# A change to a kernel

A Trainium2 kernel in raw Bass. Each change is traced through the code before it is run; then its result is given, and at the end why.

## The inputs

From the reference program:

~~~python
kernel_name = 'mk_macaron_d1_jaxref_r4_24a286'
~~~

The reference program's inputs, by name, type and shape:

~~~text
L0_attn_x: float32 [2, 2048, 256]
L0_attn_Wq: float32 [256, 256]
L0_attn_bq: float32 [256]
L0_attn_Wk: float32 [256, 256]
L0_attn_bk: float32 [256]
L0_attn_Wv: float32 [256, 256]
L0_attn_bv: float32 [256]
L0_attn_Wo: float32 [256, 256]
L0_attn_bo: float32 [256]
L0_ffn_gate_w: float32 [16, 256]
L0_ffn_Wg: float32 [16, 512, 256]
L0_ffn_Wu: float32 [16, 512, 256]
L0_ffn_Wd: float32 [16, 256, 512]
L0_ffn_Ws_g: float32 [512, 256]
L0_ffn_Ws_u: float32 [512, 256]
L0_ffn_Ws_d: float32 [256, 512]
~~~

## The kernel

This version passes the check below. Parts that the changes do not touch are left out, as marked.

~~~python
from contextlib import ExitStack
import numpy as np
B, S, D = 2, 2048, 256
N = B * S
P = 128
NT = N // P
TPB = S // P
NQ = NT // 4
E, F = 16, 512
CAP = S * 2 // E
H, HD = 16, 16
VW = HD + 1
DC = D // P
FC = F // P
ROW = D + E
# ... lines 16 to 21 stand in the diff
        self.sem, self.by, self.base, self.total = sem, by, 0, 0
    def part(self, ins, amount):
        ins.then_inc(self.sem, amount)
        self.total += amount
    def done(self, ins):
        self.part(ins, self.by)
    def bump(self, eng):
        eng.sem_inc(self.sem, self.by)
        self.total += self.by
    def at(self, n):
        return self.sem, self.base + n * self.by
    def wait(self, eng, n):
        if n > 0:
            eng.wait_ge(*self.at(n))
class Steps:
    def __init__(self, sem, names):
        self.sem, self.names, self.K = sem, names, len(names)
        self.at = {n: k for k, n in enumerate(names)}
        assert len(self.at) == self.K
        self.next = 0
    def value(self, name, i, d=0):
        c = self.at[name] + 1 + d * self.K
        return i * self.K + c
    def wait(self, eng, name, i, d=0):
        v = self.value(name, i, d)
        if isinstance(v, int) and v <= 0:
            return
        eng.wait_ge(self.sem, v)
    def done(self, ins, name):
        assert self.names[self.next] == name, (self.names[self.next], name)
        self.next = (self.next + 1) % self.K
        ins.then_inc(self.sem, 1)
    def skip(self, eng, i, names):
        first = self.at[names[0]]
        v = i * self.K + first
        if v > 0:
            eng.wait_ge(self.sem, v)
        for n in names:
            assert self.names[self.next] == n, (self.names[self.next], n)
            self.next = (self.next + 1) % self.K
        eng.sem_inc(self.sem, len(names))
def passes(eng, n, body, tail=1):
    body(0)
    if n > tail + 1:
        with eng.Fori(1, n - tail) as i:
            body(i)
    for i in range(max(1, n - tail), n):
        body(i)
class Program:
    def __init__(self, nc, ins, out):
        import concourse.bass as bass
        from concourse import mybir
        self.nc, self.bass, self.ins, self.out = nc, bass, ins, out
        self.f32, self.f32r = mybir.dt.float32, mybir.dt.float32r
        self.bf16, self.i32 = mybir.dt.bfloat16, mybir.dt.int32
        self.ACT, self.ALU, self.AX = mybir.ActivationFunctionType, mybir.AluOpType, mybir.AxisListType
        def dram(name, shape):
            return nc.dram_tensor(name, shape, self.f32, kind="Internal").ap()
        self.x1 = dram("x_after_ffn1", [N, D])
        self.x2 = dram("x_after_attn", [N, D])
        self.table = dram("token_table", [N, ROW])
        self.qk = [dram(n, [B * H * 2 * HD, S]) for n in ("q_rows", "k_rows")]
        self.shift = dram("shift", [B * H, 2, S])
    def counter(self, name, by=1):
        if name not in self.signals:
            self.signals[name] = Signal(self.own.sem(name), by)
        return self.signals[name]
    def region(self, st, name, size):
        at = self.nc.sbuf_base + -self.nc.sbuf_base % 32
        st.sb(name, [P, size // 4])
        assert self.nc.sbuf_base == at + size
        return lambda n_, shape, dt, off=0: self.nc.alloc_sbuf_tensor_at(
            f"{name}_{n_}_{self.nc.next_id()}", shape, dt, offset=at + off)
    def settle(self, eng):
        eng.sem_inc(self.settled, 1)
    def scope(self):
        st = ExitStack()
        nc = self.nc
        tag = f"{nc.next_id()}_"
        st.sb = lambda name, shape, dt=self.f32: st.enter_context(nc.sbuf_tensor(tag + name, shape, dt))
        st.ps = lambda name, shape, dt=self.f32: st.enter_context(nc.psum_tensor(tag + name, shape, dt))
        st.sem = lambda name: st.enter_context(nc.semaphore(tag + name))
        st.steps = lambda name, names: Steps(st.sem(name), names)
        return st
    def load_stack(self, eng, dst, a, head, sem):
        tab, ds = self.qk[a], self.bass.ds
        for lo, n in ((0, 2 * HD), (2 * HD, HD)) if a == 0 else ((0, HD), (HD, 2 * HD)):
            eng.dma_start(dst[lo:lo + n, :].bitcast(self.f32), tab[ds(head * (2 * HD), n), :]).then_inc(sem, 16)
    def product3(self, pe, out, w_hi, w_lo, x_hi, x_lo, start, stop):
        pe.matmul(out, w_hi, x_hi, start=start, stop=False)
        pe.matmul(out, w_hi, x_lo, start=False, stop=False)
        return pe.matmul(out, w_lo, x_hi, start=False, stop=stop)
    def load_constants(self, st):
        nc, ALU = self.nc, self.ALU
        self.ident = st.sb("ident", [P, P])
        self.tri = st.sb("tri", [P, P], self.bf16)
        self.ones = st.sb("ones", [P, P], self.bf16)
        self.ones32 = st.sb("ones32", [P, P])
        G = P // WQ
        route = st.sb("route", [P, P + G + 8 + 1 + B * E + P])
        self.spread = route[:, 0:P]
        self.own_expert = route[:, P:P + G]
        self.own_column = route[:, P + G:P + G + 8]
        self.place = route[:, P + G + 8:P + G + 9]
        self.pick = route[:, P + G + 9:P + G + 9 + B * E]
        self.same_expert = route[:, P + G + 9 + B * E:]
        self.bits = st.sb("bits", [P, NBITS], self.i32)
        self.powers = st.sb("powers", [P, NBITS])
# ... lines 130 to 145 stand in the diff
                dve.memset(self.ones32[:, :], 1.0)
                dve.memset(self.eps[:, :], EPS)
                dve.memset(self.gate[:, :, :].bitcast(self.f32), 0.0).then_inc(s_cast, 1)
                dve.wait_ge(s_in, 32)
                for k, m in enumerate((self.tri, self.ones)):
                    dve.tensor_copy(m[:, :], raw[:, k * P:(k + 1) * P])
                dve.tensor_copy(self.powers[:, :], self.bits[:, :])
                dve.wait_ge(s_gate, 16)
                dve.wait_ge(s_cast, 1)
                at = 3 * 2 * E
                dve.tensor_copy(self.gate[:, :, at:at + E], gate[:, :, :]).then_inc(s_cast, 1)
                dve.wait_ge(s_cast, 2)
# ... lines 158 to 164 stand in the diff
        KN = 6
        with self.scope() as t, nc.Block() as blk:
            KB = 1024
# ... lines 168 to 178 stand in the diff
            eo = t.sb("eo", [P, 2, 4, D])
            xr = t.sb("xr", [P, 2, 4, ROW])
            wt = t.sb("wt", [P, 2, 4])
            scores = t.sb("scores", [P, 4, B, 4, E])
            rows = t.sb("rows", [P, 4, P])
            idx = t.sb("idx", [P, E, B, CAP // P], self.i32)
            st6, mv = t.sb("st6", [P, 2, 4, 6]), t.sb("mv", [P, 2, 4, 2])
            std, rstd, shift = (t.sb(n_, [P, 2, 4]) for n_ in ("std", "rstd", "shift"))
            mx = t.sb("mx", [P, NT])
            cand, either, drop = (t.sb(n_, [P, 1], self.i32) for n_ in ("cand", "either", "drop"))
            ge, cnt = t.sb("ge", [P, 4 * P], bf16), t.sb("cnt", [P, 1])
            pGU = t.ps("pGU", [P, 4, W])
            pD = t.ps("pD", [P, 2, 2, D])
            pX, pC = t.ps("pX", [P, W]), t.ps("pC", [P, W])
            spare = xr[:, :, :, :].rearrange("p k q w -> p k (q w)")
            lg, dif, ex = (spare[:, k, o:o + NT * E].rearrange("p (t e) -> p t e", e=E)
                           for k, o in ((0, 0), (0, NT * E), (1, 0)))
            lgT = spare[:, 1, NT * E:NT * E + W]
            pL = lambda b: pD[:, b, :, :].rearrange("p r d -> p (r d)")
            by_tile = lambda b: (pX, pC)[b][:, :].rearrange("p (t h e) -> p t e h", h=2, e=E)
            pT = lambda q, c: pGU[:, 2 * (q % 2) + c, :]
            pG, pU = (lambda b: pGU[:, b, :]), (lambda b: pGU[:, 2 + b, :])
            turned = lambda c: (pX, pC)[c][:, :]
            xq = lambda q: xq_all[:, q, :, :]
            xn = lambda q: xn_all[:, q % KN, :, :]
            def weight(k, w, h):
                return wts[k][:, 2 * w + h, :].rearrange("p (c f) -> p c f", c=FC if w == 2 else DC)
            slot = lambda s: 1 if s < J else s % 2
            column = lambda s: s if s < J else s % 2
            sig = self.counter
            s_x = [sig(f"x{q}", 16) for q in range(J)]
            s_raw = [sig(f"raw{w}", 16) for w in range(3)]
            s_stored = [sig(f"stored{k}", 16) for k in range(KN)]
            s_scores = sig("scores_stored", 16 * 4 * B)
            s_res = [sig(f"res{k}", 16) for k in range(2)]
            s_so = [sig(f"shared_out{k}", 16) for k in range(2)]
            s_rows = [sig(f"gathered{k}", 64) for k in range(2)]
            s_sc = [sig(f"scattered{k}", 64) for k in range(2)]
            s_lg, s_lgT = sig("pe_lg"), sig("act_lgT")
            s_LT, s_L, s_turned, s_T, s_G, s_U, s_D, s_tot, s_rpe = (sig("pe_" + n_) for n_ in
                ("LT", "L", "rows", "T", "G", "U", "D", "tot", "route"))
            s_std, s_xn, s_xh, s_ex, s_gelu, s_hh, s_wh, s_tok = (sig("act_" + n_) for n_ in
                ("std", "xn", "xh", "ex", "gelu", "hh", "wh", "tok"))
            s_st6, s_mv, s_rstd, s_shift, s_xl, s_soft, s_rowed, s_mul, s_hl, s_ev, s_wl, s_wt, s_dif, s_cnt, s_v, s_go, s_hot, s_idx = (
                sig("dve_" + n_) for n_ in ("stats", "mv", "rstd", "shift", "xl", "soft", "rows", "mul", "hl", "ev", "wl", "wt",
                                            "dif", "cnt", "route", "go", "hot", "idx"))
            s_wls = sig("pool_wl")
            hooks = [(1, h) for h in "cfg"] + [(s, h) for s in range(2, J + 1) for h in "abcdefg"]
            search = {at: n for n, at in enumerate(hooks[:NBITS])}
            TE = TPB * E
            G = P // WQ
            NG = E // G
            FAR, ROUND = 4096.0, float(3 << 22)
            diag = t.sb("diag", [P, B * E])
            thr, need = t.sb("thr", [P, B, E]), t.sb("need", [P, B, E])
            gt, eq, sel = (t.sb(n_, [P, B, TPB, E], bf16) for n_ in ("gt", "eq", "sel"))
            hi, lo = t.sb("hi", [P, B * TE], bf16), t.sb("lo", [P, B * TE], bf16)
            own = t.sb("own", [P, B, NG, WQ, G])
            found = t.sb("found", [P, B, NG, 2, G])
            best = t.sb("best", [P, 1], self.i32)
            rank, quot = spare[:, 0, 0:B * TE], spare[:, 0, B * TE:2 * B * TE]
            fits = spare[:, 1, 0:B * TE].rearrange("p (b t e) -> p b t e", b=B, e=E)
            mine = spare[:, 1, B * TE:2 * B * TE].rearrange("p (c w g) -> p c w g", w=8, g=G)
            hot_hi = columns_at[0]("hot_hi", [P, TPB * NG, WQ, G], bf16)
            hot_lo = columns_at[0]("hot_lo", [P, WQ, TE], bf16, 8 * KB)
            tok = columns_at[1]("tok", [P, 2, WQ, TE], bf16)
            flat = lambda a_: a_[:, :, :, :].rearrange("p b t e -> p (b t e)")
            by_expert = pC[:, 0:B * E].rearrange("p (b e) -> p b e", e=E)
            p_rank = pC[:, :].rearrange("p (b t e) -> p b t e", b=B, e=E)
            p_tok = pC[:, :].rearrange("p (n c w) -> p n c w", n=NG, c=2)
            linked = [0]
            by_four = lambda a_: a_.rearrange("p (j t) e -> p j t e", t=4)
            def link(v, m):
                linked[0] += 1
                s_v.done(m)
                s_v.wait(v, linked[0])
            def thresholds(v):
                s_go.done(v.tensor_scalar(diag[:, :], self.pick, best[:, :].bitcast(f32), None, ALU.mult))
            def masks(v):
                v.wait_ge(*s_rpe.at(1))
                link(v, v.tensor_copy(thr[:, :, :], by_expert))
                for b in range(B):
                    tb = thr[:, b, :].unsqueeze(1).unsqueeze(1).to_broadcast([P, 4, 4, E])
                    v.tensor_tensor(by_four(gt[:, b, :, :]), scores[:, :, b, :, :], tb, ALU.is_gt)
                    m = v.tensor_tensor(by_four(eq[:, b, :, :]), scores[:, :, b, :, :], tb, ALU.is_equal)
                link(v, m)
                s_go.bump(v)
            def needed(v):
                v.wait_ge(*s_rpe.at(2))
                s_go.done(v.tensor_scalar(need[:, :, :], by_expert, -1.0, float(CAP), ALU.mult, ALU.add))
            def select(v):
                v.wait_ge(*s_rpe.at(3))
                for b in range(B):
                    nb = need[:, b, :].unsqueeze(1).to_broadcast([P, TPB, E])
                    m = v.tensor_tensor(fits[:, b, :, :], p_rank[:, b, :, :], nb, ALU.is_le)
                link(v, m)
                link(v, v.tensor_tensor(flat(fits), flat(fits), flat(eq), ALU.mult))
                link(v, v.tensor_tensor(flat(sel), flat(fits), flat(gt), ALU.add))
                s_go.bump(v)
            def slots(v):
                v.wait_ge(*s_rpe.at(4))
                link(v, v.scalar_tensor_tensor(rank, flat(sel), -FAR, pC[:, :], ALU.mult, ALU.add))
                link(v, v.tensor_scalar(rank, rank, FAR - 1.0, None, ALU.add))
                link(v, v.tensor_scalar(quot, rank, 1.0 / WQ, 0.5 / WQ - 0.5, ALU.mult, ALU.add))
            def digits(v):
                link(v, v.tensor_scalar(quot, quot, ROUND, None, ALU.add))
                link(v, v.tensor_scalar(quot, quot, ROUND, None, ALU.subtract))
# ... lines 286 to 305 left out
                cols = own[:, b, :, :, :].rearrange("p n w g -> p (n w) g")
                link(v, v.tensor_tensor(cols, cols, self.own_expert.unsqueeze(1).to_broadcast([P, NG * WQ, G]), ALU.mult))
                if b == B - 1:
                    s_go.bump(v)
            def rows_of(v):
                v.wait_ge(*s_rpe.at(7))
                link(v, v.tensor_tensor(mine, pC[:, :].rearrange("p (c w g) -> p c w g", w=8, g=G),
                                        self.own_column.unsqueeze(1).unsqueeze(3).to_broadcast([P, B * NG * 2, 8, G]), ALU.mult))
                link(v, v.tensor_reduce(found[:, :, :, :, :].rearrange("p b n h g -> p (b n h) g"),
                                        mine.rearrange("p c w g -> p c g w"), AX.X, ALU.add))
                for b in range(B):
                    m = v.tensor_scalar(idx[:, :, b, :].rearrange("p (n g) h -> p n h g", g=G), found[:, b, :, :, :],
                                        float(b * S), None, ALU.add)
                s_idx.done(m)
            def times_tile(a, b, quarter):
                a.wait_ge(*s_hot.at(b + 1))
                s_rpe.wait(a, 4 + b)
                for tt in range(quarter * TPB // 4, (quarter + 1) * TPB // 4):
                    cols = slice(tt * E, (tt + 1) * E)
                    m = a.activation(tok[:, 1, :, cols], hot_lo[:, :, cols], ACT.Copy, scale=float(tt))
                s_tok.done(m)
            def spread_thresholds(t_):
                t_.wait_ge(*s_go.at(1))
                s_rpe.done(t_.matmul(pC[:, 0:B * E], self.ones32[:, :], diag[:, :], start=True, stop=True))
            def counts(t_):
                t_.wait_ge(*s_go.at(2))
                for tt in range(TPB):
                    m = t_.matmul(by_expert, self.ones[:, :], gt[:, :, tt, :], start=tt == 0, stop=tt == TPB - 1)
                s_rpe.done(m)
            def ranks(t_, mask, go):
                s_go.wait(t_, go)
                t_.matmul(pC[:, :], self.tri[:, :], flat(mask), start=True, stop=False)
                for tt in range(TPB - 1):
                    m = t_.matmul(p_rank[:, :, tt + 1:, :], self.ones[:, :],
                                  mask[:, :, tt, :].unsqueeze(2).to_broadcast([P, B, TPB - 1 - tt, E]),
                                  start=False, stop=tt == TPB - 2)
                s_rpe.done(m)
            def tokens_of(t_, b):
                s_go.wait(t_, 5 + b)
                t_.wait_ge(*s_tok.at(4 * (b + 1)))
                for g in range(NG):
                    for tt in range(TPB):
                        c0 = tt * E + g * G
                        m = t_.matmul(pC[:, g * 2 * WQ * G:(g + 1) * 2 * WQ * G].rearrange("p (c w g) -> p c w g", c=2, g=G),
                                      hot_hi[:, tt * NG + g, :, :].rearrange("p w g -> p (w g)"), tok[:, :, :, c0:c0 + G],
                                      start=tt == 0, stop=tt == TPB - 1)
                s_rpe.done(m)
            def spread_rows(t_):
                t_.wait_ge(*s_go.at(7))
                s_rpe.done(t_.matmul(pC[:, :], self.spread, own[:, :, :, :, :].rearrange("p b n w g -> p (b n w g)"),
                                     start=True, stop=True))
            R = J - 2
            route_dve = {(R - 1, "g"): [thresholds], (R, "a"): [masks], (R, "b"): [needed], (R, "d"): [select], (R, "e"): [slots],
                         (R, "f"): [digits], (R, "g"): [lambda v: low_digit(v, 0)],
                         (R + 1, "a"): [lambda v: high_digit(v, 0)],
                         (R + 1, "f"): [lambda v: columns_of(v, 0), lambda v: low_digit(v, 1)],
                         (R + 1, "g"): [lambda v: high_digit(v, 1)],
                         (R + 2, "f"): [lambda v: columns_of(v, 1)], (R + 3, "a"): [rows_of]}
            route_act = {(R + 1, 0): [lambda a: times_tile(a, 0, 0), lambda a: times_tile(a, 0, 1)],
                         (R + 1, 1): [lambda a: times_tile(a, 0, 2)], (R + 1, 2): [lambda a: times_tile(a, 0, 3)],
                         (R + 2, 0): [lambda a: times_tile(a, 1, 0), lambda a: times_tile(a, 1, 1)],
                         (R + 2, 1): [lambda a: times_tile(a, 1, 2)], (R + 2, 2): [lambda a: times_tile(a, 1, 3)]}
            route_pe = {(R - 1, "g"): [spread_thresholds], (R, "a"): [counts], (R, "b"): [lambda t_: ranks(t_, eq, 3)],
                        (R, "d"): [lambda t_: ranks(t_, sel, 4)], (R + 1, "e"): [lambda t_: tokens_of(t_, 0)],
                        (R + 2, "g"): [lambda t_: tokens_of(t_, 1)], (R + 2, "d"): [spread_rows]}
            quads = lambda a_: a_.rearrange("(q t p) d -> q p t d", t=4, p=P)
            tv, xv, ov = quads(self.table[:, 0:D]), quads(x), quads(out)
            shared_src = [self.ins[n_].rearrange("(c p) f -> p c f", p=P) for n_ in ("WsgT", "WsuT", "WsdT")]
            expert_src = [self.ins[n_].rearrange("e (c p) f -> e p c f", p=P) for n_ in ("WgT", "WuT", "WdT")]
            def split_hi(a, k, w):
                s_wh.done(a.activation(weight(k, w, 0), raw[w][:, :, :], ACT.Copy))
            def split_lo(eng, k, w, by):
                by.done(eng.tensor_tensor(weight(k, w, 1), raw[w][:, :, :], weight(k, w, 0).bitcast(f32), ALU.subtract))
            @blk.sync
            def _(sp):
                def load_x(q):
                    s_x[q].done(sp.dma_start(xq(q), xv[q]))
                def load_weight(e, w):
                    s_wl.wait(sp, 3 * (e - 1) + w + 1)
                    s_raw[w].done(sp.dma_start(raw[w][:, :, :], expert_src[w][e]))
# ... lines 386 to 393 stand in the diff
                    load_x(q)
                load_residual(0)
                load_residual(1)
                for w in range(3):
                    sp.wait_ge(*s_wls.at(w + 1))
                    s_raw[w].done(sp.dma_start(raw[w][:, :, :], expert_src[w][0]))
                sp.wait_ge(*s_soft.at(B))
                with nc.allow_non_contiguous_dma(reason="64-byte rows"):
                    for b in range(B):
                        for j in range(4):
                            s_scores.part(sp.dma_start(self.table[:, D:ROW].rearrange("(b j t p) e -> b j p t e", b=B, t=4, p=P)[b][j],
                                                       scores[:, j, b, :, :]), 16)
                load_residual(2)
                load_residual(3)
                for w in range(3):
                    load_weight(1, w)
                for d in range(4, J):
                    load_residual(d)
                for e in range(2, E):
                    for w in range(3):
                        load_weight(e, w)
            @blk.tensor
            def _(t_):
                def turn_x(q):
                    t_.wait_ge(*s_xn.at(q + 1))
                    s_xh.wait(t_, 2 * (q - 1))
                    s_xl.wait(t_, 2 * (q - 1))
                    for j in range(4):
                        for c in range(DC):
                            m = t_.transpose(pT(q, c)[:, j * P:(j + 1) * P], xn(q)[:, j, c * P:(c + 1) * P], self.ident[:, :])
                    s_LT.done(m)
                def logits(q):
                    t_.wait_ge(*s_xl.at(2 * (q + 1)))
                    b, r = q // 4, q % 4
                    for c in range(DC):
                        for h in range(2):
                            m = t_.matmul(pL(b), self.gate[:, c, (3 - r) * 2 * E:(3 - r) * 2 * E + P], XT[h][:, q, c, :],
                                          start=(r, c, h) == (0, 0, 0), stop=(r, c, h) == (3, DC - 1, 1))
                    s_L.done(m)
                def turn_logits(b):
                    t_.wait_ge(*s_lgT.at(b + 1))
                    for j in range(4):
                        m = t_.transpose((pX, pC)[b][:, j * P:(j + 1) * P], lgT[:, j * P:(j + 1) * P], self.ident[:, :])
                    s_lg.done(m)
                def side(s, h):
                    if h == "l":
                        turn_logits(1)
                    if (s, h) in search:
                        s_cnt.wait(t_, search[s, h] + 1)
                        s_tot.done(t_.matmul(pC[:, 0:1], self.same_expert[:, :], cnt[:, :], start=True, stop=True))
                    for step in route_pe.get((s, h), []):
                        step(t_)
                def gu(s, f, hook={}):
                    i = s - 1
                    n, k, col = 4 * i + f, slot(i), column(i)
                    if f == 0:
                        s_xl.wait(t_, 2 * max(i + 1, J))
                        if i < J:
                            t_.wait_ge(*s_wls.at(2))
                        else:
                            s_wl.wait(t_, 3 * (i - J) + 2)
                    for w, (ps, user, by) in enumerate(((pG, s_gelu, s_G), (pU, s_mul, s_U))):
                        user.wait(t_, n - 1)
                        for c in range(DC):
                            cols = slice(f * P, (f + 1) * P)
                            m = self.product3(t_, ps(f % 2), weight(k, w, 0)[:, c, cols], weight(k, w, 1)[:, c, cols],
                                              XT[0][:, col, c, :], XT[1][:, col, c, :], c == 0, c == DC - 1)
                            if c == DC - 1:
                                by.done(m)
                            if (w, c) in hook:
                                side(s, hook[w, c])
                def down(s, h, hook={}):
                    d = s - 2
                    k = slot(d)
                    if h == 0:
                        t_.wait_ge(*s_hl.at(4 * (d + 1)))
                        if d < J:
                            t_.wait_ge(*s_wls.at(3))
                        else:
                            s_wl.wait(t_, 3 * (d - J) + 3)
# ... lines 474 to 535 left out
            def _(a):
# ... lines 537 to 540 left out
                def normalize(q):
# ... lines 542 to 545 left out
                    for j in range(4):
                        m = a.activation(xn(q)[:, j, :], xq(q)[:, j, :], ACT.Identity, bias=shift[:, q % 2, j:j + 1],
# ... lines 548 to 626 left out
            def _(v):
                def statistics(q):
                    v.wait_ge(*s_x[q].at(1))
                    s_mv.wait(v, q - 1)
                    for j in range(4):
                        m = v.bn_stats(st6[:, q % 2, j, :], xq(q)[:, j, :])
# ... lines 633 to 722 left out
                def gate_weights(item):
                    s_ev.wait(v, 2 * (item - 1))
                    col = xr[:, item % 2, :, :].rearrange("p q w -> p w q")[:, D + item - J:D + item - J + 1, :]
# ... lines 726 to 857 left out
    def projections(self, st, x):
        nc, ALU, ACT, bass, AX = self.nc, self.ALU, self.ACT, self.bass, self.AX
        f32, f32r, bf16, sig = self.f32, self.f32r, self.bf16, self.counter
        J, W, KS = NQ, 4 * P, 3
        with self.scope() as t, nc.Block() as blk:
            w = [t.sb(f"w{h}", [P, DC, 3 * D], f32r) for h in range(2)]
            raw = t.sb("raw", [P, DC, 3 * D])
# ... lines 865 to 867 left out
            xq = t.sb("xq", [P, 3, 4, D])
            xn = t.sb("xn", [P, 2, 4, D])
# ... lines 870 to 880 left out
            pV = t.ps("pV", [P, 2, 2, D])
# ... lines 882 to 892 left out
            def _(sp):
                def load(q):
                    s_xn.wait(sp, q - 2)
                    s_x[q % 3].done(sp.dma_start(xq[:, q % 3, :, :], xv[q]))
# ... lines 897 to 906 left out
                s_w.done(sp.dma_start(raw[:, :, 0:2 * D], self.ins["WqkT"].rearrange("(c p) f -> p c f", p=P)))
                s_w.done(sp.dma_start(raw[:, :, 2 * D:], self.ins["WvT"].rearrange("(c p) f -> p c f", p=P)))
                load(1)
                s_c.done(sp.dma_start(bias[:, :], self.ins["b_rows"]))
                s_c.done(sp.dma_start(trig[:, :, :], self.ins["c_rope"]))
# ... lines 912 to 926 left out
            def _(t_):
# ... lines 928 to 944 left out
                def values(q):
                    for r in range(2):
                        s_ve.wait(t_, 2 * (q - 1) + r + 1)
                        for j in range(2):
                            tok = slice((2 * r + j) * P, (2 * r + j + 1) * P)
                            for c in range(DC):
                                m = self.product3(t_, pV[:, r, j, :], xT[0][:, q % 2, c, tok], xT[1][:, q % 2, c, tok],
                                                  w[0][:, c, 2 * D:], w[1][:, c, 2 * D:], c == 0, c == DC - 1)
# ... lines 953 to 978 left out
            def _(a):
# ... lines 980 to 983 left out
                def normalize(q):
                    a.wait_ge(*s_shift.at(q + 1))
                    s_T.wait(a, 2 * (q - 1))
                    for j in range(4):
                        m = a.activation(xn[:, q % 2, j, :], xq[:, q % 3, j, :], ACT.Identity, bias=shift[:, q % 2, j:j + 1],
# ... lines 989 to 1036 left out
            def _(v):
                def statistics(q):
                    s_x[q % 3].wait(v, q // 3 + 1)
                    s_mv.wait(v, q - 1)
                    for j in range(4):
                        m = v.bn_stats(st6[:, q % 2, j, :], xq[:, q % 3, j, :])
# ... lines 1043 to 1236 left out
        k, pair, at = g % 2, hh // 2, 64 * (hh % 2) + 3 * HD
        head = g * 4 + hh
        self.s_ld[k][pair].part(sp.dma_start(self.sq[at:at + 2, k, pair, :].bitcast(self.f32), self.shift[head]), 16)
    def attention(self, x, out):
        nc, ALU, ACT, bass = self.nc, self.ALU, self.ACT, self.bass
        f32, f32r, sig = self.f32, self.f32r, self.counter
# ... lines 1243 to 1247 left out
        with self.scope() as t, nc.Block() as blk:
# ... lines 1249 to 1252 left out
            yb = self.rows_at("yb", [P, NT, D], f32)
            raw = t.sb("raw", [P, DC, D])
            wo = [t.sb(f"wo{h}", [P, DC, D], f32r) for h in range(2)]
            bias = t.sb("bias", [P, 2, D])
            yT = [t.sb(f"yT{h}", [P, DC, 512], f32r) for h in range(2)]
            xq, ob = t.sb("xq", [P, 2, 4, D]), t.sb("ob", [P, 2, 4, D])
# ... lines 1259 to 1280 left out
            assert len(side) == 42
# ... lines 1282 to 1299 left out
            def _(sp):
                def residual(m):
                    if m >= 2:
                        s_free.wait(sp, place[m - 2, "B", 3] + 1)
                    s_xin[m % 2].done(sp.dma_start(xq[:, m % 2, :, :], quads(x)[m]))
# ... lines 1305 to 1313 left out
                s_w.done(sp.dma_start(raw[:, :, :], self.ins["WoT"].rearrange("(c p) f -> p c f", p=P)))
                for k in range(2):
                    s_b.done(sp.dma_start(bias[:, k, :], self.ins["b_qkvo"][0:1, (2 + k) * D:(3 + k) * D].partition_broadcast(P)))
# ... lines 1317 to 1336 left out
            def _(t_):
# ... lines 1338 to 1370 left out
                def project(m_, kind, r):
# ... lines 1372 to 1376 left out
                    else:
                        t_.wait_ge(*s_wh.at(2))
                        t_.wait_ge(*s_yT.at(2 * (2 * m_ + 2)))
                        for c in range(DC):
                            m = self.product3(t_, pT[:, 0:D], yT[0][:, c, r * P:(r + 1) * P], yT[1][:, c, r * P:(r + 1) * P],
# ... lines 1382 to 1420 left out
            def _(v):
                def copy(n):
                    j = number[n]
                    v.wait_ge(*s_O.at(n + 1))
                    if j >= 2:
                        s_side.wait(v, place["T", last[j - 2]] + 1)
                    s_copy.done(v.tensor_copy(oT[:, j % 2, :], pO[:, :]))
                def heads_of(n):
                    j, (g, qb, kt) = number[n], work[n]
                    if j == 0:
                        for k in range(3):
                            self.s_rows[k].wait(v, (2 * NQ - k + 2) // 3)
                    v.wait_ge(*s_side.at(place["T", n] + 1))
                    heads = pT[:, :].rearrange("p (t h w) -> p t h w", t=4, w=32)
                    s_rs.done(v.reciprocal(rs[:, j % 2, :, :], heads[:, :, :, HD]))
                    v.wait_ge(*s_rs.at(j + 1))
                    at = (g % GB) * GH * HD
                    mine = yb[:, (g // GB) * TPB + 4 * qb:(g // GB) * TPB + 4 * qb + 4, at:at + GH * HD]
                    by_head = mine.rearrange("p t (h w) -> p t h w", w=HD)
                    s_free.done(v.tensor_tensor(by_head, heads[:, :, :, 0:HD],
                                                rs[:, j % 2, :, :].unsqueeze(3).to_broadcast([P, 4, GH, HD]), ALU.mult))
                    v.wait_ge(*s_free.at(place["T", n] + 1))
                    v.wait_ge(*s_b.at(2))
                    s_y.done(v.tensor_tensor(mine, mine, bias[:, 0, at:at + GH * HD].unsqueeze(1).to_broadcast([P, 4, GH * HD]), ALU.add))
                def split(m, c):
                    v.wait_ge(*s_side.at(place[m, "A", c] + 1))
                    if m >= 1:
                        s_side.wait(v, place[m - 1, "B", 3] + 1)
                    s_yT.done(v.tensor_copy(yT[0][:, c, :], pT[:, :]))
                    v.wait_ge(*s_yT.at(2 * (2 * m + c) + 1))
                    s_yT.done(v.tensor_tensor(yT[1][:, c, :], pT[:, :], yT[0][:, c, :].bitcast(f32), ALU.subtract))
                    v.wait_ge(*s_yT.at(2 * (2 * m + c) + 2))
                    s_free.bump(v)
                def with_bias(m):
                    s_xin[m % 2].wait(v, m // 2 + 1)
                    s_xb.done(v.tensor_tensor(xq[:, m % 2, :, :], xq[:, m % 2, :, :],
                                              bias[:, 1, :].unsqueeze(1).to_broadcast([P, 4, D]), ALU.add))
                def add(m, j):
                    if j == 0:
                        v.wait_ge(*s_xb.at(m + 1))
                        s_out[m % 2].wait(v, m // 2)
                    v.wait_ge(*s_side.at(place[m, "B", j] + 1))
                    s_free.done(v.tensor_tensor(ob[:, m % 2, j, :], pT[:, 0:D], xq[:, m % 2, j, :], ALU.add))
                def project(m, kind, r):
                    if kind == "A":
                        if r == 0:
                            with_bias(m)
                        split(m, r)
                    else:
                        add(m, r)
                v.wait_ge(*s_w.at(1))
                s_wh.done(v.tensor_copy(wo[0][:, :, :], raw[:, :, :]))
                v.wait_ge(*s_wh.at(1))
                s_wh.done(v.tensor_tensor(wo[1][:, :, :], raw[:, :, :], wo[0][:, :, :].bitcast(f32), ALU.subtract))
                for n in range(NS + 3):
                    if n - 1 in number:
                        copy(n - 1)
                    if n in side:
                        project(*side[n])
                    if n - 3 in number:
                        heads_of(n - 3)
                for piece in pieces:
                    project(7, *piece)
    def attn(self, x, out):
        sig = self.counter
        with self.scope() as st:
            self.unsafe = st.sb("unsafe", [1, 1], self.i32)
            self.sq_at, self.sk_at = (self.region(st, n_, 32 * 1024) for n_ in ("sq", "sk"))
            self.sq = self.sq_at("rows", [P, 2, 2, S], self.f32r)
            self.sk = self.sk_at("rows", [P, 2, 2, S], self.f32r)
            self.s_clear = sig("pool_clear")
            self.vres = st.sb("vres", [P, NT, H * VW + 16])
            self.rows_at = self.region(st, "rows", 32 * 1024)
            self.s_rows = [sig(f"rows_stored{k}", 64) for k in range(3)]
            self.s_ld = [[sig(f"loaded{k}{pair}", 16 * 10) for pair in range(2)] for k in range(2)]
            self.projections(st, x)
            self.exact_shift()
            self.attention(x, out)
def build(nc, ins, out):
    prog = Program(nc, ins, out)
# ... lines 1501 to 1507 stand in the diff
    a = {k: np.asarray(v) for k, v in inputs.items()}
    p = np.arange(P)
    same = (p[:, None] % E == p[None, :] % E) & (p[:, None] // (P // B) == p[None, :] // (P // B))
    masks = np.concatenate([p[:, None] <= p[None, :], np.ones((P, P))], 1).astype(np.float32)
    be = np.arange(B * E)
    pick = p[:, None] == ((be // E) * (P // B) + be % E)[None, :]
    route = np.concatenate([p[:, None] // 8 == p[None, :] // 8, p[:, None] % 8 == np.arange(P // WQ)[None, :],
                            p[:, None] % 8 == np.arange(8)[None, :], p[:, None], pick, same], 1).astype(np.float32)
    theta = (np.float32(1.0) / np.power(np.float32(10000.0), np.arange(0, HD, 2, dtype=np.float32) / np.float32(HD))).astype(np.float32)
    ang = (np.arange(1, S + 1, dtype=np.float32)[:, None] * theta[None, :]).astype(np.float64)
    rope = np.stack([np.cos(ang), np.sin(ang)]).astype(np.float32)
    HF = HD // 2
    by_half = lambda w: w.reshape(H, 2, HF, -1).transpose(1, 0, 2, 3).reshape(D, -1)
    t = lambda w: np.ascontiguousarray(w.T)
    te = lambda w: np.ascontiguousarray(np.transpose(w, (0, 2, 1)))
    return {
        "x": a["L0_attn_x"].reshape(N, D),
        "WqkT": np.ascontiguousarray(np.concatenate([by_half(a["L0_attn_Wq"]), by_half(a["L0_attn_Wk"])], 0).T),
        "b_rows": np.ascontiguousarray(np.concatenate([by_half(a["L0_attn_bq"]), by_half(a["L0_attn_bk"])]).reshape(4, P).T),
        "WvT": t(a["L0_attn_Wv"]), "WoT": t(a["L0_attn_Wo"]),
        "b_qkvo": np.concatenate([a["L0_attn_bq"], a["L0_attn_bk"], a["L0_attn_bv"], a["L0_attn_bo"]]).reshape(1, 4 * D),
        "gate_wT": t(a["L0_ffn_gate_w"]),
        "WgT": te(a["L0_ffn_Wg"]), "WuT": te(a["L0_ffn_Wu"]), "WdT": te(a["L0_ffn_Wd"]),
        "WsgT": t(a["L0_ffn_Ws_g"]), "WsuT": t(a["L0_ffn_Ws_u"]), "WsdT": t(a["L0_ffn_Ws_d"]),
        "c_ident": np.eye(P, dtype=np.float32),
        "c_masks": masks, "c_route": route,
        "c_bits": np.ascontiguousarray(np.broadcast_to(1 << np.arange(NBITS - 1, -1, -1), (P, NBITS))).astype(np.int32),
        "c_rope": np.ascontiguousarray(np.tile(rope.transpose(2, 0, 1), (H, 1, 1))),
    }
def kernel(**inputs):
    import concourse.bacc as bacc
    from concourse import mybir
    from concourse.bass_utils import run_bass_kernel_spmd
    nc = bacc.Bacc("TRN2", target_bir_lowering=False, num_devices=1)
    arrays = layout(inputs)
    ins = {n: nc.dram_tensor(n, a.shape, mybir.dt.from_np(a.dtype), kind="ExternalInput").ap()
           for n, a in arrays.items()}
    out = nc.dram_tensor("out", [N, D], mybir.dt.float32, kind="ExternalOutput").ap()
    build(nc, ins, out)
    r = run_bass_kernel_spmd(nc, [arrays], core_ids=[0])
    return r.results[0]["out"].reshape(B, S, D)
~~~

## The check

Each version is built for the chip and then run in the instruction-level simulator with its race detector on. The run must end, and the outputs must be finite and agree with the reference within bounds. A version can fail by a data race, a semaphore race, a deadlock, NaN or inf, wrong values, a read of memory that it has not written, or a refusal by the build. The simulator fills memory that was never written with NaN and refuses most reads of bytes that still belong to an earlier tile. The race detector takes semaphore waits and drains, with what follows from them, as order. Queue order serves between TensorE's matmuls and transposes, except in the row-tile case below; on another engine it does not order a compute instruction's write after an earlier compute instruction's read, whatever the distance. It also counts as data races, when nothing orders them, two engines on one PSUM bank and 32-partition quadrant, reads included; two matmuls from different row tiles of one tiling mode into one bank and quadrant; and two Pool instructions in which different Q7 cores both read or both write the same 16 partitions, the cores being counted from each operand's start partition. A wait on an engine's compute instruction covers its earlier compute instructions. Most reads of SBUF or PSUM bytes last written under another tensor's name are refused, padding included.

## Change 1, to the kernel above

~~~diff
--- before.py
+++ after.py
@@ -16,6 +16,8 @@
 WQ = 16
 EPS = 1e-5
 SAFE_NORMS = 14000.0
+XQ_AT = 112 * 1024
+EARLY = 2
 NBITS = 30
 class Signal:
     def __init__(self, sem, by):
@@ -130,16 +132,24 @@
         self.gate = st.sb("gate", [P, DC, 7 * 2 * E], self.f32r)
         self.eps = st.sb("eps", [P, 1])
         self.settled = st.sem("settled")
+        at = nc.sbuf_base + -nc.sbuf_base % 32 + XQ_AT
+        first_x = nc.alloc_sbuf_tensor_at("first_x", [P, EARLY, 4, D], self.f32, offset=at)
+        self.x_at = at
         with self.scope() as t, nc.Block() as blk:
             raw, gate = t.sb("raw", [P, 2 * P]), t.sb("gate_raw", [P, DC, E])
             s_in, s_id, s_gate, s_cast = t.sem("in"), t.sem("ident"), t.sem("gate_in"), t.sem("cast")
             @blk.sync
             def _(sp):
+                def load_x(q):
+                    self.counter(f"x{q}", 16).done(sp.dma_start(first_x[:, q, :, :], self.ins["x"].rearrange("(q t p) d -> q p t d", t=4, p=P)[q]))
+                load_x(0)
                 sp.dma_start(self.ident[:, :], self.ins["c_ident"]).then_inc(s_id, 16)
                 sp.dma_start(raw[:, :], self.ins["c_masks"]).then_inc(s_in, 16)
                 sp.dma_start(self.bits[:, :], self.ins["c_bits"]).then_inc(s_in, 16)
                 sp.dma_start(gate[:, :, :], self.ins["gate_wT"].rearrange("(c p) e -> p c e", p=P)).then_inc(s_gate, 16)
                 sp.dma_start(route[:, :], self.ins["c_route"]).then_inc(s_id, 16)
+                for q in range(1, EARLY):
+                    load_x(q)
                 sp.wait_ge(s_id, 32)
             @blk.vector
             def _(dve):
@@ -158,7 +168,7 @@
                 dve.tensor_tensor(self.gate[:, :, at + E:at + 2 * E], gate[:, :, :], self.gate[:, :, at:at + E].bitcast(self.f32),
                                   ALU.subtract).then_inc(s_cast, 1)
                 dve.wait_ge(s_cast, 3)
-    def ffn(self, x, out):
+    def ffn(self, x, out, first=0):
         nc, ALU, ACT, AX, bass = self.nc, self.ALU, self.ACT, self.AX, self.bass
         f32, f32r, bf16 = self.f32, self.f32r, self.bf16
         J, NI, W = NQ, NQ + E, 4 * P
@@ -168,11 +178,13 @@
             region = lambda name, size: self.region(t, name, size)
             columns_at = [region(f"columns{h}", 32 * KB) for h in range(2)]
             weights_at = [region(f"weights{k}", 24 * KB) for k in range(2)]
+            hidden_base = nc.sbuf_base + -nc.sbuf_base % 32
             hidden_at = region("hidden", 32 * KB)
             XT = [columns_at[h]("XT", [P, J, DC, W], f32r) for h in range(2)]
             wts = [weights_at[k]("wts", [P, 6, DC * F], f32r) for k in range(2)]
             xn_all = weights_at[0]("xn", [P, KN, 4, D], f32)
             hT = [hidden_at(f"hT{h}", [P, 2, FC, W], f32r, 16 * KB * h) for h in range(2)]
+            assert first == 0 or self.x_at == hidden_base
             xq_all = hidden_at("xq", [P, J, 4, D], f32)
             raw = [t.sb("raw_g", [P, DC, F]), t.sb("raw_u", [P, DC, F]), t.sb("raw_d", [P, FC, D])]
             gl, hf = t.sb("gl", [P, 2, W]), t.sb("hf", [P, 2, W])
@@ -386,8 +398,8 @@
                 def load_residual(d):
                     s_so[d % 2].wait(sp, d // 2)
                     s_res[d % 2].done(sp.dma_start(eo[:, d % 2, :, :], xv[d]))
-                load_x(0)
-                load_x(1)
+                for q in range(first, 2):
+                    load_x(q)
                 for w in range(3):
                     s_raw[w].done(sp.dma_start(raw[w][:, :, :], shared_src[w]))
                 for q in range(2, J):
@@ -1501,7 +1513,7 @@
     with prog.scope() as st:
         prog.own, prog.signals = st, {}
         prog.load_constants(st)
-        prog.ffn(ins["x"], prog.x1)
+        prog.ffn(ins["x"], prog.x1, first=EARLY)
         prog.attn(prog.x1, prog.x2)
         prog.ffn(prog.x2, out)
 def layout(inputs):
~~~

### Trace

1. The hunks in order.
- Constants: `XQ_AT = 112 * 1024`, `EARLY = 2`.
- `load_constants`: a new SBUF tensor `first_x`, shape `[P, 2, 4, D]` fp32, placed by `alloc_sbuf_tensor_at` at the aligned base plus `XQ_AT`; `self.x_at` keeps the address. Two new SP DMAs fill `first_x[:, 0]` and `first_x[:, 1]` from `ins["x"]` and increment the counters `x0` and `x1` by 16.
- `ffn` gains the argument `first=0`.
- `hidden_base` is computed before the region `hidden`, and an assert compares it with `self.x_at`.
- The sync program of `ffn`: `load_x(0)`, `load_x(1)` become `for q in range(first, 2)`; touches `xq_all`, `s_x[0]`, `s_x[1]`.
- `build`: the first `ffn` call passes `first=EARLY`; the second keeps 0.

2. The address. Does the assert hold? Let A be `nc.sbuf_base` rounded up to 32 after `self.eps` is allocated; `st.sem("settled")` takes no SBUF. Then `x_at = A + 114688`. The inner scope with `raw` and `gate_raw` closes before `ffn`, which opens a scope from the same base. The first allocations shown in `ffn` are two regions of 32 KB and two of 24 KB: 32768 × 2 + 24576 × 2 = 114688 bytes. `region` asserts `self.nc.sbuf_base == at + size`, so each region starts at the aligned base and has no slack. All sizes are multiples of 32, so `hidden_base = A + 114688`. The printed kernel shows `region = lambda ...` directly after `KB = 1024`, with no allocation between. The two values agree and the assert lets the build go on. In the second call `first == 0` short-circuits it.

3. Extent and overlap in `load_constants`. `first_x` takes 2 × 4 × 256 × 4 = 8192 bytes per partition, from A + 114688 to A + 122880, far below the 224 KiB of a partition. The inner scope's `raw` is 256 × 4 = 1024 bytes and `gate_raw` is 2 × 16 × 4 = 128 bytes, both just above A. They lie over 110 KiB below `first_x`, so the constant loads and the new loads write disjoint bytes. `xq_all = hidden_at("xq", [P, J, 4, D], f32)` with J = NQ = 8 spans 32768 bytes from `hidden_base`, 4096 per quad; `xq(0)` is bytes 0 to 4095 and `xq(1)` is 4096 to 8191. These coincide byte for byte with `first_x[:, 0]` and `first_x[:, 1]`.

4. The new DMAs as operands. The source is `ins["x"]` rearranged as `"(q t p) d -> q p t d"`, the same expression as `quads`; index `[q]` gives `[128, 4, 256]`, matching `first_x[:, q, :, :]`. Both sides are fp32, so no cast is asked of the SP queue. Partitions come from dim 0 on the SBUF side, and the last dim is a contiguous run of 1024 bytes. Each DMA increments its own semaphore by 16. The data is the data `xv[q]` would have brought, since the first call is `prog.ffn(ins["x"], ...)`.

5. The counters. Is `self.signals` there when `counter` is called? `build` sets `prog.own, prog.signals = st, {}` before `prog.load_constants(st)`, so `x0` and `x1` are created on the outer scope and outlive both blocks. In `ffn`, `sig(f"x{q}", 16)` finds the names present and returns the same `Signal` objects, with `total` 16 each. The reader waits `v.wait_ge(*s_x[q].at(1))`, which is `base + 16`. `Signal.__init__` sets `base` to 0. The printed lines of `ffn` show no update of `base`; the place where it is advanced between phases is left out. With base 0 in the first call the wait is for 16, and each of `x0`, `x1` gets exactly one increment of 16 before the second call, as before the change. In the second call `range(0, 2)` issues both loads again, so the totals reach 32 as they did. No two DMAs in flight share one of these semaphores.

6. Order of the early write against its readers. The end of the constants block has `sp.wait_ge(s_id, 32)`, whose count is made by `ident` and `route` only. The Trainium skill, DMA: Bandwidth & Descriptors, states that completion is not first-in first-out per issuing engine, so the trace does not rely on this wait for the two x loads. The order comes from `x0` and `x1`. `statistics(q)` on VectorE waits on `s_x[q]` at 16 before `bn_stats(..., xq(q)[:, j, :])`, for q = 0 and q = 1 alike. `normalize(q)` reads `xq(q)` with `shift` as bias; its waits are left out and are untouched by the diff. The later writes to these bytes through `hT` follow the same chain as before. The first read is ordered after the write by `v.wait_ge(*s_x[q].at(1))`.

7. What went with the removed lines. In the first call `range(2, 2)` is empty. The printed `load_x` of `ffn` is the single line `s_x[q].done(sp.dma_start(xq(q), xv[q]))` and holds no wait, so no wait disappears. The loop `for q in range(2, J)` still loads quads 2 to 7 under `xq`, bytes 8192 to 32767 of the region, which do not touch `first_x`.

8. The names. Who writes the bytes of `xq(0)` under the name that reads them? The writer is the tensor named `"first_x"`. The reader is made by `region`'s lambda, which calls `alloc_sbuf_tensor_at(f"{name}_{n_}_{self.nc.next_id()}", ...)`, giving a name of the form `hidden_xq_<id>`. These are two tensors at one address. Before the change `dma_start(xq(q), xv[q])` wrote quads 0 and 1 under `hidden_xq_<id>`. After it, in the first call, that DMA runs only for q = 2 to 7. Could another line write `xq(0)` under its own name first? The printed uses of `xq(q)` are the DMA, `bn_stats` and the activation, and the last two read it. The diff adds no alias, copy or handing-over between `first_x` and `xq_all`: `first_x` is a local of `load_constants`, and only its address `self.x_at` is passed on. So `statistics(0)` passes its wait at 16, skips `s_mv.wait(v, -1)` as n is not positive, and at j = 0 reads bytes 0 to 1023 of the region through `hidden_xq_<id>`, bytes last written under `first_x`. The check refuses most reads of bytes last written under another tensor's name. This happens on every schedule, and quad 1 would meet the same refusal.

9. Weighing. The build should go through: the assert's two sides both come to A + 114688, and the new DMAs are legal. Semaphore counts are unchanged per phase, and the wait on `x0` orders the write before the read, so neither a deadlock nor a race is shown by the printed lines. The values in those bytes are right. The one certain fault is the read in `bn_stats` of `xq(0)` under a name that never wrote it, among the first VectorE instructions of the first `ffn`. The forecast is a refusal of that read as memory still holding another tensor's data.

Verdict before the run: it reads memory that it has not written, or goes out of bounds (chance of passing: 7 in 100).

### Result

The version read memory that it had not written, or went out of bounds.

~~~text
RuntimeError: Attempt to read data for sbuf tensor hidden_xq_107_108 (id: 30) accessed memory that's potentially conflicting with
  - first_x_50 (line 136, 
~~~

## Trying a fix

Step 8 found this fault: the refused reader `hidden_xq_107_108` is `xq_all`, and `first_x_50` (line 136, where the message is cut) is the early writer. A repair must read quads below `first` through `first_x`; the one `xq` lambda serves both printed readers.

~~~diff
--- before.py
+++ after.py
@@ -135,5 +135,5 @@
         at = nc.sbuf_base + -nc.sbuf_base % 32 + XQ_AT
         first_x = nc.alloc_sbuf_tensor_at("first_x", [P, EARLY, 4, D], self.f32, offset=at)
-        self.x_at = at
+        self.x_at, self.first_x = at, first_x
         with self.scope() as t, nc.Block() as blk:
             raw, gate = t.sb("raw", [P, 2 * P]), t.sb("gate_raw", [P, DC, E])
@@ -212,5 +212,5 @@
             pG, pU = (lambda b: pGU[:, b, :]), (lambda b: pGU[:, 2 + b, :])
             turned = lambda c: (pX, pC)[c][:, :]
-            xq = lambda q: xq_all[:, q, :, :]
+            xq = lambda q: self.first_x[:, q, :, :] if q < first else xq_all[:, q, :, :]
             xn = lambda q: xn_all[:, q % KN, :, :]
             def weight(k, w, h):
~~~

In the first call quads 0 and 1 are written and read as `first_x`, and quads 2 to 7 as `xq_all`; the second call has `first == 0` and keeps `xq_all` throughout. Addresses, counts and space do not change. The refused read suggests that the wait at 16 had passed. The remaining risk is a left-out line that reads `xq_all` directly, or a second fault that the refusal hid; neither looks likely. Chance of passing: 88 in 100.

The patched version passed the check.

The run confirms that the early loads pass once quads below `first` are read through `first_x`; no chip ran it. The patch only quiets the check: addresses, waits and data stay as they were, and no part of the change is given up. "A repair must read quads below `first` through `first_x`" is too strong: one tensor of J quads, allocated in `load_constants` and used as `xq_all`, would also give one name.

## Why change 1 failed

The rule comes from the check as stated: most reads of bytes last written under another tensor's name are refused, even where address and data are right. Before the change `dma_start(xq(q), xv[q])` wrote quads 0 and 1 through the same `xq` that the readers use, which protected them.

By the printed lines only the checker objects: the same bytes hold `x`, and `v.wait_ge(*s_x[q].at(1))` waits for the full 16 of that DMA.

The trace in hindsight. Step 8 decided it, and the pass of the patched version bears it out. Step 5 rested on left-out lines for where `base` is advanced and for whether the `s_x` of `projections` shares the counters `x0` and `x1`, on which its count of one increment before the second call depends; steps 6 and 8 rested on the left-out waits of `normalize` and the partly printed `ffn`. The failing run already settled that the assert of step 2 held, since the build went through to a run. The patched version keeps the counters, waits and address, so its pass supports steps 2, 5 and 6. The message does not confirm `bn_stats` at j = 0 as the refused instruction; that remains likely.

To carry over. When a load is moved ahead into a tensor placed by `alloc_sbuf_tensor_at` over a later phase's buffer, check that the later readers index the tensor that was written. An assert on equal addresses does not make two names one tensor for the check.
